# A change to a kernel

A Trainium2 kernel in raw Bass. Each change is traced through the code before it is run; then its result is given, and at the end why.

## The inputs

From the reference program:

~~~python
kernel_name = 'mk_vit_tower_d1_tok_img256_r4_9300f0'
~~~

The reference program's inputs, by name, type and shape:

~~~text
x: float32 [4, 1, 1024, 64]
L0_tok_d_gamma_batched: float32 [1024, 1024]
L0_tok_Wq: float32 [64, 64]
L0_tok_bq: float32 [64]
L0_tok_Wk: float32 [64, 64]
L0_tok_bk: float32 [64]
L0_tok_Wv: float32 [64, 64]
L0_tok_bv: float32 [64]
L0_tok_Wo: float32 [64, 64]
L0_tok_bo: float32 [64]
L0_tok_prelu_a: float32 []
L0_attn_Wx: float32 [64, 128]
L0_attn_bx: float32 [128]
L0_attn_Wbc: float32 [64, 256]
L0_attn_bbc: float32 [256]
L0_attn_Wd: float32 [64, 128]
L0_attn_bd: float32 [128]
L0_attn_Wy: float32 [128, 64]
L0_attn_by: float32 [64]
L0_ffn_gate_w: float32 [64, 16]
L0_ffn_gate_b: float32 [16]
L0_ffn_w1: float32 [16, 64, 128]
L0_ffn_w2: float32 [16, 64, 128]
L0_ffn_w3: float32 [16, 128, 64]
~~~

## The kernel

This version passes the check below. Parts that the changes do not touch are left out, as marked.

~~~python
from contextlib import ExitStack
import concourse.bass as bass
from concourse import mybir
F32 = mybir.dt.float32
BF16 = mybir.dt.bfloat16
I32 = mybir.dt.int32
ALU = mybir.AluOpType
ACT = mybir.ActivationFunctionType
AX_X = mybir.AxisListType.X
PE_ENGINE = mybir.EngineType.PE
SP_ENGINE = mybir.EngineType.SP
P = 128
NB, T, D = 4, 1024, 64
CH = 128
NE, HID = 16, 128
HALVES, UNITS = 2, 4
LAST = UNITS - 1
BH = NB // HALVES
CW = T // 2
JT = T // P
UT = BH * CW // P
TT = UT // BH
STEPS = JT
ALL_STEPS = UNITS * STEPS
DENSE_UNIT = 3
ROUTED_UNITS = (0, 1, 2)
PARTS = len(ROUTED_UNITS)
GB = 4
PAIRS = GB // 2
OWN = NE
OWN_GROUPS = OWN // GB
SHARED = 2 * UT
GROUPS = (OWN + SHARED) // GB
ROUTED = PARTS * GROUPS
def part_of(u):
    return ROUTED_UNITS.index(u)
def part_and_group(n):
    return divmod(n, GROUPS)
SHARED_NO = {n: i for i, n in enumerate(n for n in range(ROUTED) if part_and_group(n)[1] >= OWN_GROUPS)}
SHARED_AT = {i: n for n, i in SHARED_NO.items()}
DENSE = 2 * NE
ALL_GROUPS = ROUTED + DENSE
ALL_PAIRS = ALL_GROUPS // 2
EPS = 1e-5
LAST_TILES = 4
COMBINES = UT // LAST_TILES
D0, X0, B0, C0, SSMCOLS = 0, 128, 256, 384, 512
BK, BQ, BX, BB, BC, BD, PRELU, BO, BY, NVEC = 0, 1, 2, 3, 4, 5, 6, 7, 8, 9
NEG_A, NEG_BO, HALF_BD, NDER = 0, 1, 2, 3
VW, VB, VO, VCOLS = 0, 128, 256, 320
CG = P + 2 * NE
BEAT = {
    "relu": (1, 1), "sq1": (2, 2), "std1": (2, 4), "tanh_table": (6, 4), "turned": (4, 4), "tanh": (14, 6),
    "keep": (15, 11), "half": (21, 21), "sqrt_table": (14, 15), "sq2": (18, 18), "std2": (18, 18), "h": (20, 21),
    "center1": (2, 2), "turn": (5, 6), "d": (7, 7), "x": (8, 8), "b": (10, 12), "c": (12, 14), "out": (15, 16),
    "center2": (16, 17), "turn_h": (21, 19), "count": (24, 21), "owner_row": (28, 14), "prelu": (0, 0),
    "var1": (0, 3), "scale1": (5, 4), "xs": (9, 10), "bx": (11, 12), "scan0": (12, 14), "scan1": (12, 15),
    "read": (13, 15), "residual": (14, 15), "var2": (17, 18), "scale2": (18, 18), "rows2": (18, 1),
    "logits": (19, 18), "mark0": (19, 19), "one0": (22, 19), "mark1": (22, 20), "one1": (22, 21), "place": (26, 24),
    "slots": (26, 24), "spread": (26, 27), "owners": (31, 35), "weights": (24, 22), "dispatch": (4, 22),
}
ROUTING = ("count", "owner_row", "place", "slots", "spread", "owners")
DENSE_WORK = ("dispatch",)
MIX_LAG = 1
MIX_BUFS = 3
PV_LAG = 3
UB = 2 * STEPS
BEATS = UNITS * UB - 2 + PV_LAG + max(last for _, last in BEAT.values()) + 1
FIRST_PROJ_BEAT = 2
PROJ1_BEATS = {5: "V", 7: "K0", 8: "Q0", 9: "K1", 10: "Q1"}
GATE_W_BEAT = 12
SLOT_BUFS = 2
ACT_BUFS = 4
WEIGHTS_AFTER = (-2, -2, -2, -2, 1, 3, 3, 6, 7, 7, 8, 8)
GIVEN_PAIR = 6
FIRST_SPREAD = 8
X_PAIR = 4
FFN_BEAT = 62
FFN_RATES = (4, 4, 0, 1, 1, 0, 2, 1, 1, 0, 2, 0, 1, 0, 1, 0, 0, 0, 1, 2, 1, 2, 4, 0, 3, 0, 1)
POOL_ORDER = ("s0", "s1", "s2", "g0", "g1", "g2")
PIECES = 4
WEIGHT_BUFS = 8
RES_BUFS = 2
SPLIT = 3
LEAD = 2
DENSE_RUNS = (0, 0, 0, 32)
FIRST_TURN = 18
def items():
    order, e = [], 0
    for r, n in enumerate(DENSE_RUNS):
        order += [("dense", k) for k in range(e, e + n)]
        e += n
        if r < PARTS:
            order += [("routed", g) for g in range(r * GROUPS, (r + 1) * GROUPS)]
    return order
ITEMS = items()
ROUTED_POS = [ITEMS.index(("routed", g)) for g in range(ROUTED)]
DENSE_POS = [ITEMS.index(("dense", k)) for k in range(DENSE)]
COMBINE_AFTER = (11, 13, 15, 17, 21, 24)
WARM = 30
def unit_end(u):
    return UB * (u + 1) - 2 + PV_LAG
def due(name, m):
    units = ROUTED_UNITS if name in ROUTING else (DENSE_UNIT,) if name in DENSE_WORK else range(UNITS)
    return [u for u in units if m - unit_end(u) == BEAT[name][u == LAST]]
def scores_at(m):
    step = m // 2 if m % 4 == 2 else (m + 1) // 2
    return [step] if m % 4 in (2, 3) and 0 < step < ALL_STEPS else []
def pv_at(m):
    step = 2 * (m // 4 - 1) + m % 4
    return [step] if m % 4 < 2 and 0 <= step < ALL_STEPS else []
def piece_at(n):
    return n // PIECES - LEAD, n % PIECES
def expert_pieces_at(m):
    k = m - FFN_BEAT
    if not 0 <= k < len(FFN_RATES):
        return []
    first = sum(FFN_RATES[:k])
    return [piece_at(i) for i in range(first, first + FFN_RATES[k])]
def routed_pair(i):
    kind, g = ITEMS[2 * i] if 0 <= i < ALL_PAIRS else ("", 0)
    return g // 2 if kind == "routed" else None
END_AT = tuple(DENSE_POS[(c + 1) * NE - 1] // 2 + 1 for c in range(2))
TURN_AT = (max(END_AT[0] + 1, FIRST_TURN), END_AT[1])
ADD_AT = (TURN_AT[0] + 1, TURN_AT[1])
EARLY_PIECES = sum(len(expert_pieces_at(m)) for m in range(BEATS))
def out_order():
    order = []
    routed = [(u, m) for u in ROUTED_UNITS for m in range(COMBINES)]
    for n in range(ALL_PAIRS + 2):
        order += [part for part, at in zip(routed, COMBINE_AFTER) if at == n]
        if n in ADD_AT:
            order.append((DENSE_UNIT, ADD_AT.index(n)))
    return order
OUT_ORDER = out_order()
def build_layer(nc, xT, dgT, wqk, vecs, wssm, wgate, rows, wvo, wy, w12, w3, out):
    with ExitStack() as ctx:
        def sb(name, shape, dt=F32):
            return ctx.enter_context(nc.sbuf_tensor(name, shape, dt))
        def sem(name):
            return ctx.enter_context(nc.semaphore(name))
        slots_dram = [nc.dram_tensor(f"slots{r}", [GROUPS * GB * P, D], F32).ap() for r in range(PARTS)]
        results_dram = [nc.dram_tensor(f"results{r}", [GROUPS * GB * P, D], F32).ap() for r in range(PARTS)]
# ... lines 144 to 180 left out
        before = sb("before", [P, P], BF16)
# ... lines 182 to 186 left out
        zeros = sb("zeros", [P, 256])
        logits = sb("logits", [P, UT, NE])
        best = sb("best", [P, 2, UT])
        top = sb("top", [P, 2, UT, NE])
# ... lines 191 to 204 left out
        weight = sb("weight", [P, UNITS, UT, 2])
        slots = sb("slots", [P, SLOT_BUFS, 2 * GB, D])
        slots_t = sb("slots_t", [P, 2, 2 * PAIRS, P])
        silu = sb("silu", [P, 2, 2, PAIRS * P])
# ... lines 209 to 211 left out
        nT2 = sb("nT2", [P, CW])
        dispatch = sb("dispatch", [P, 2, UT, NE])
        pick = xs[:, 0, :].bitcast(BF16).rearrange("p (e m) -> p e m", e=NE)
        spare_xs = xs[:, 1, :].bitcast(BF16)
# ... lines 216 to 220 left out
        ring = ctx.enter_context(nc.psum_tensor("ring", [P, 4, CW], F32))
        acc = ctx.enter_context(nc.psum_tensor("acc", [P, CW], F32))
        side = ctx.enter_context(nc.psum_tensor("side", [P, 2, CW], F32))
        turn = ctx.enter_context(nc.psum_tensor("turn", [P, CW], F32))
# ... lines 225 to 249 left out
        slot_done, owner_done = sem("slot_done"), sem("owner_done")
        spread_done, owner_row = sem("spread_done"), sem("owner_row")
        diff_done, half_done = sem("diff_done"), sem("half_done")
        raw_taken, scale_done = sem("raw_taken"), sem("scale_done")
        scattered = [sem(f"scattered{i}") for i in range(PARTS)]
        ld_slots = [sem(f"ld_slots{i}") for i in range(SLOT_BUFS)]
        sturned, sin_done = sem("sturned"), sem("sin_done")
        hid_done, silu_done, act_done = sem("hid_done"), sem("silu_done"), sem("act_done")
        res_done, res_read = sem("res_done"), sem("res_read")
        stored = [sem(f"stored{i}") for i in range(RES_BUFS)]
        gathered = [sem(f"gathered{i}") for i in range(PARTS * COMBINES)]
        x_turned, nT2_done = sem("x_turned"), sem("nT2_done")
        pieces_zeroed, pick_done = sem("pieces_zeroed"), sem("pick_done")
# ... lines 263 to 269 left out
        def unit_of(u):
            return u // 2, u % 2
        def load_of_dg(th, j):
            return ld_dg[4 * th + j // 2]
        def rows_b(b):
            return slice(b * D, (b + 1) * D)
        def slots_bank(i):
            return ring[:, i, :] if i < 2 else acc[:, :]
        result_bank = turn[:, :]
        sum_bank = side[:, 0, 0:CW // 2]
        x_bank = side[:, 0, :]
        given_bank = side[:, 1, :]
        def spread_bank(e):
            if e % 2 == 1:
                return side[:, 1, :]
            return side[:, 0, :] if e < NE // 2 else acc[:, :]
        def turned_sum(c):
            return side[:, 1, 0:GB * D]
        def cg_tiles():
            return side[:, :, 0:2 * CG].rearrange("p k (t c) -> p k t c", c=CG)
        def count_bank(u):
            return turn[:, 0:(UT + 1) * NE]
        def owner_bank(u):
            return turn[0:1, CW - SHARED:CW]
        def own_expert(block):
            return NE - 1 - block
        def hidden_banks(n):
            return ring[:, 2 * (n % 2):2 * (n % 2) + 2, :]
        def tiles(bank):
            return bank.rearrange("p (i d) -> p i d", d=D)
        KQ_ORDER = ("K0", "Q0", "K1", "Q1")
        def kq_bank(hh, name):
            if hh == 0:
                return side[:, 0 if name[0] == "K" else 1, :]
            return {"K0": turn[:, :], "Q0": side[:, 0, :], "K1": side[:, 1, :], "Q1": turn[:, :]}[name]
        def v_bank(hh, c):
            return (turn[:, :], acc[:, :])[c] if hh == 0 else side[:, c, :]
        def kq_part(hh, name):
            c = int(name[1])
            return kq[:, hh, 0 if name[0] == "K" else 1, c * CW:(c + 1) * CW]
        @block.sync
        def _(sp):
            def load_x(hh, c):
                sp.dma_start(xs[:, hh, c * CW:(c + 1) * CW],
                             xT[hh * BH:(hh + 1) * BH, :, c * CW:(c + 1) * CW].rearrange("b d t -> (b d) t")
                             ).then_inc(ld_x[hh][c], 16)
            def load_dg(th, jj):
                sp.dma_start(dg[:, th, 2 * jj:2 * jj + 2, :],
                             dgT[2 * jj * P:(2 * jj + 2) * P, th * CW:(th + 1) * CW]
                             .rearrange("(a p) t -> p a t", p=P)).then_inc(ld_dg[4 * th + jj], 16)
# ... lines 320 to 340 left out
            def load_slots(i):
                r, g = part_and_group(2 * i)
                if g == 0:
                    sp.wait_ge(scattered[r], 16 * 2 * UT)
                if i >= SLOT_BUFS:
                    sp.wait_ge(sturned, i - SLOT_BUFS + 1)
                sp.dma_start(slots[:, i % SLOT_BUFS, :, :],
                             slots_dram[r][g * GB * P:(g + 2) * GB * P, :]
                             .rearrange("(n p) c -> p n c", p=P)).then_inc(ld_slots[i % SLOT_BUFS], 16)
            def load_weights(k):
                r, g = part_and_group(SHARED_AT[k])
                if g == OWN_GROUPS:
                    sp.wait_ge(owner_done, r + 1)
                _, owner = nc.values_load_multi_w_load_instructions(
                    owner_i[0:1, k * GB:(k + 1) * GB], engines=[SP_ENGINE], min_val=0, max_val=NE - 1,
                    skip_runtime_bounds_check_because="the owner of a block is at most NE - 1")
                if k >= WEIGHT_BUFS:
                    sp.wait_ge(hid_done, ROUTED_POS[SHARED_AT[k - WEIGHT_BUFS]] + 1)
                for j in range(GB):
                    sp.dma_start(w12_shared[rows_b(j % 2), k % WEIGHT_BUFS, j // 2, :],
                                 w12[bass.ds(owner[j] * D, D), :]).then_inc(ld_shared[k % WEIGHT_BUFS], 16)
# ... lines 362 to 369 left out
            def out_tiles(u, i0, n_tiles, b):
                hh, c = unit_of(u)
                t0, nt = c * TT + i0 // BH, n_tiles // BH
                sp.dma_start(
                    out[hh * BH + b, t0 * P:(t0 + nt) * P, :].rearrange("(t p) d -> p t d", p=P),
                    h[:, u, i0:i0 + n_tiles, :].rearrange("p (t b) d -> p t b d", b=BH)[:, :, b, :]).then_inc(out_done, 16)
            done = 0
            for u, m in OUT_ORDER:
                if u == DENSE_UNIT:
                    sp.wait_ge(summed, m + 1)
                else:
                    done += 1
                    sp.wait_ge(combined, done)
# ... lines 383 to 386 left out
        def _(pool):
            n = [0]
            def link(ins):
                n[0] += 1
                ins.then_inc(consts_pool, 1)
                pool.wait_ge(consts_pool, n[0])
# ... lines 393 to 401 left out
            link(pool.memset(center_m[D:P, D:P], -1.0 / D))
            link(pool.tensor_tensor(center_m[:, :], center_m[:, :], ident[:, :], ALU.add))
            link(pool.affine_select(out=before[:, :], in_=ones[:, :], compare_op=ALU.is_gt, fill=0.0,
                                    base=0, pattern=[[1, P]], channel_multiplier=-1))
            link(pool.memset(eps[:, :], EPS))
            link(pool.memset(ones16[:, :], 1.0))
            link(pool.memset(first_slot[:, :], 0.0))
            link(pool.memset(chosen[:, UT, :], 0.0))
            link(pool.iota(iota_i[:, :], [[-1, NE]], NE, 0))
            link(pool.tensor_copy(rank_of[:, :], iota_i[:, :]))
            link(pool.iota(iota_i[:, :], [[P, NE]], 0, P))
            pool.tensor_copy(block_at[:, :], iota_i[0:SHARED, :]).then_inc(consts, 1)
            pool.wait_ge(kq_proj, 4 * HALVES)
            pool.wait_ge(v_proj, 2 * HALVES)
            pool.memset(pieces[:, :, :, :], 0.0).then_inc(pieces_zeroed, 1)
            link(pool.tensor_copy(ident_b[:, :], ident[:, :]))
            link(pool.memset(pick[:, :, :], 1.0))
            for b in range(BH):
                half = pick[:, :, rows_b(b)]
                link(pool.affine_select(out=half, in_=half, compare_op=ALU.is_ge, fill=0.0,
                                        base=-D * b, pattern=[[-SPLIT, NE], [0, D]], channel_multiplier=1))
                link(pool.affine_select(out=half, in_=half, compare_op=ALU.is_ge, fill=0.0,
                                        base=D * b + SPLIT - 1, pattern=[[SPLIT, NE], [0, D]], channel_multiplier=-1))
            pool.nop().then_inc(pick_done, 1)
            def scatter(u):
                r = part_of(u)
                pool.wait_ge(zeroed, 16 * PARTS)
                pool.wait_ge(norm_done[1], u + 1)
                pool.wait_ge(slot_done, r + 1)
                for i in range(UT):
                    for k in range(2):
                        pool.indirect_dma_start(
                            out=slots_dram[r], out_offset=bass.IndirectOffsetOnAxis(ap=slot_i[:, r, k, i:i + 1], axis=0),
                            in_=n2[:, u % 2, i, :], in_offset=None).then_inc(scattered[r], 16)
            def gather(u):
                r = part_of(u)
                for i in range(RES_BUFS):
                    pool.wait_ge(stored[i], 16 * ((r + 1) * GROUPS // 2 // RES_BUFS))
                for i in range(UT):
                    for k in range(2):
                        pool.indirect_dma_start(
                            out=back_v[:, r, i, k, :], out_offset=None, in_=results_dram[r],
                            in_offset=bass.IndirectOffsetOnAxis(ap=slot_i[:, r, k, i:i + 1], axis=0)
                        ).then_inc(gathered[r * COMBINES + i // LAST_TILES], 16)
            for name in POOL_ORDER:
                u = int(name[1])
                if name[0] == "s":
                    scatter(u)
                else:
                    gather(u)
        @block.scalar
        def _(s):
            def take_kq(hh, name):
                n = 4 * hh + KQ_ORDER.index(name)
                s.wait_ge(kq_proj, n + 1)
                col = BK if name[0] == "K" else BQ
                s.activation(kq_part(hh, name), kq_bank(hh, name), ACT.Identity, bias=vec[:, col:col + 1]).then_inc(kq_done, 1)
            def relus(u):
                s.wait_ge(pv_done, (u + 1) * STEPS)
                if u >= 1:
                    s.wait_ge(c_done, u)
                if u >= 2:
                    s.wait_ge(h2_done, u - 1)
                s.activation(hT[:, u % 2, :], acc[:, :], ACT.Relu, bias=vec[:, BO:BO + 1]).then_inc(relu_done, 1)
                s.activation(relu_neg[:, :], acc[:, :], ACT.Relu, scale=-1.0, bias=der[:, NEG_BO:NEG_BO + 1]).then_inc(relu_done, 1)
            def norm_squares(which, u):
                s.wait_ge(cen_done[which], u + 1)
                if which == 0 and u >= 1:
                    s.wait_ge(var_done[1], u)
                if which == 1:
# ... lines 472 to 474 left out
                rows_ = (turn[:, :], n2[:, u % 2].rearrange("p i d -> p (i d)"))[which]
                if u == LAST:
                    s.activation(squares[:, :, :].rearrange("p i d -> p (i d)"), rows_, ACT.Square).then_inc(squared[which], 1)
                    return
                for i in range(UT):
                    last = s.activation(squares[:, i, :], rows_[:, i * D:(i + 1) * D], ACT.Square, accum_out=stats[:, which, 0, i:i + 1])
                last.then_inc(var_done[which], 1)
            def take_raw(u):
                s.wait_ge(cen_done[1], u + 1)
                if u >= 2:
                    s.wait_ge(scattered[part_of(u - 2)], 16 * 2 * UT)
                s.activation(n2[:, u % 2].rearrange("p (k t b) d -> p k t (b d)", k=2, b=BH), cg_tiles()[:, :, :, 0:P],
                             ACT.Copy).then_inc(raw_taken, 1)
            def norm_std(which, u):
                s.wait_ge(var_done[which], u + 1)
                s.activation(stats[:, which, 1, :], stats[:, which, 0, :], ACT.Sqrt, scale=1.0 / D,
                             bias=eps[:, 0:1]).then_inc(std_done[which], 1)
            def scale_rows(u):
                s.wait_ge(scale_done, u + 1)
                s.wait_ge(raw_taken, u + 1)
                for i in range(UT):
                    last = s.activation(n2[:, u % 2, i, :], n2[:, u % 2, i, :], ACT.Copy, scale=stats[:, 1, 2, i:i + 1])
                last.then_inc(norm_done[1], 1)
            def load_table(u, n, func):
                s.activation(spare[:, 4 * u + n:4 * u + n + 1], eps[:, :], func)
            def take_turned(u):
                s.wait_ge(turned, u + 1)
                s.activation(nT[:, :], turn[:, :], ACT.Copy).then_inc(nT_done, 1)
            def take_d(u):
                s.wait_ge(d_done, u + 1)
                if u >= 1:
                    s.wait_ge(wy_done, u)
                    s.wait_ge(scan_done, 2 * u)
                s.activation(tnh[:, :, :], side[:, :, :], ACT.Tanh, scale=0.5, bias=der[:, HALF_BD:HALF_BD + 1]).then_inc(tanh_done, 1)
                s.wait_ge(tanh_done, u + 1)
                s.activation(drive[:, :, :], tnh[:, :, :], ACT.Copy, scale=0.5, bias=0.5).then_inc(sig_done, 1)
            def take_keep(u):
                s.activation(keep[:, :, :], tnh[:, :, :], ACT.Copy, scale=-0.5, bias=0.5).then_inc(keep_done, 1)
            def take_h(u):
                s.wait_ge(h2_done, u + 1)
                s.activation(h[:, u].rearrange("p i d -> p (i d)"), side[:, 1, :], ACT.Copy).then_inc(h_done, 1)
            def take_x(u):
                s.wait_ge(x_turned, 1)
                s.activation(nT2[:, :], x_bank, ACT.Copy).then_inc(nT2_done, 1)
            def take_given():
                s.wait_ge(given_turned, 1)
                s.activation(given_t[:, :], given_bank, ACT.Copy).then_inc(given_done, 1)
            def take_sum(c):
                s.wait_ge(res_done, DENSE_POS[(c + 1) * NE - 1] + 1)
                s.activation(sum_t[:, c, :], sum_bank, ACT.Copy).then_inc(sum_done, 1)
            def half_tanhs(u):
                s.wait_ge(diff_done, u + 1)
                s.activation(half_tanh[:, u], diff[:, u], ACT.Tanh, scale=0.5).then_inc(half_done, 1)
            def take_slots(i):
                s.wait_ge(sturned, i + 1)
                if i >= 2:
                    s.wait_ge(hid_done, ROUTED_POS[2 * (i - 2) + 1] + 1)
                s.activation(slots_t[:, i % 2].rearrange("p n c -> p (n c)"), slots_bank(i), ACT.Copy).then_inc(sin_done, 1)
            def silus(n):
                s.wait_ge(hid_done, n + 1)
                if n >= 2:
                    s.wait_ge(act_done, n - 1)
                s.activation(silu[:, n % 2], hidden_banks(n)[:, :, 0:PAIRS * P], ACT.Silu).then_inc(silu_done, 1)
            def take_result(i):
                s.wait_ge(res_done, ROUTED_POS[2 * i + 1] + 1)
                if i >= RES_BUFS:
                    s.wait_ge(stored[i % RES_BUFS], 16 * (i // RES_BUFS))
                s.activation(res[:, i % RES_BUFS].rearrange("p n d -> p (n d)"), result_bank, ACT.Copy).then_inc(res_read, 1)
                r, g = part_and_group(2 * i)
                s.wait_ge(res_read, i + 1)
                s.dma_start(results_dram[r][g * GB * P:(g + 2) * GB * P, :]
                            .rearrange("(n p) d -> p n d", p=P), res[:, i % RES_BUFS]).then_inc(stored[i % RES_BUFS], 16)
            def expert_piece(i, piece):
                if piece == 0 and routed_pair(i + 1) is not None:
                    take_slots(routed_pair(i + 1))
                if piece in (1, 2) and 0 <= i < ALL_PAIRS:
                    silus(2 * i + piece - 1)
                if piece == 1 and i == X_PAIR:
                    take_x(DENSE_UNIT)
                if piece == 1 and i == GIVEN_PAIR:
                    take_given()
                if piece == 3:
                    if routed_pair(i - 1) is not None:
                        take_result(routed_pair(i - 1))
                    if i in END_AT:
                        take_sum(END_AT.index(i))
# ... lines 561 to 569 left out
            for m in range(BEATS):
# ... lines 571 to 587 left out
                for u in due("rows2", m):
                    if u < LAST:
                        scale_rows(u)
                for u in due("tanh_table", m):
# ... lines 592 to 607 left out
        def _(pe):
            def warm_up(n):
                for i in range(n):
                    pe.matmul(ring[:, 0, 0:P], ones[:, :], ones[:, :], start=True, stop=True)
            def project_kq(hh, name):
# ... lines 613 to 615 left out
                if hh == 0 and c == 1:
                    pe.wait_ge(kq_done, 1 if name == "K1" else 2)
                if hh == 1 and name == "K0":
                    pe.wait_ge(v_done, 1)
# ... lines 620 to 623 left out
                pe.wait_ge(ld_x[hh][c], 16)
                w0 = 0 if name[0] == "K" else P
                pe.matmul(kq_bank(hh, name), wqk_sb[:, w0:w0 + P], xs[:, hh, c * CW:(c + 1) * CW],
                          start=True, stop=True).then_inc(kq_proj, 1)
            def project_v(hh, c):
                pe.wait_ge(wv_done, 2 if c == 0 else 3)
                if hh == 1:
                    pe.wait_ge(kq_done, 4)
                pe.wait_ge(ld_x[hh][c], 16)
                for j in range(JT // 2):
                    x0 = c * CW + j * P
                    mm = pe.matmul(v_bank(hh, c)[:, j * P:(j + 1) * P], xs[:, hh, x0:x0 + P], wv[:, :], start=True, stop=True)
                mm.then_inc(v_proj, 1)
# ... lines 637 to 666 left out
            def center1(u):
                pe.wait_ge(prelu_done, u + 1)
                if u == 0:
                    pe.wait_ge(kq_done, 8)
                else:
                    pe.wait_ge(nT_done, u)
                if u >= 2:
# ... lines 674 to 679 left out
            def turn_norm(u):
                pe.wait_ge(norm_done[0], u + 1)
                rows_ = n1[:, :, :].rearrange("p (t b) d -> p t (b d)", b=BH)
                for t in range(TT):
                    mm = pe.transpose(turn[:, t * P:(t + 1) * P], rows_[:, t, :], ident[:, :])
                mm.then_inc(turned, 1)
            def product(col, done):
                for b in range(BH):
                    mm = pe.matmul(side[:, b, :], wssm_sb[rows_b(b), col:col + CH], nT[rows_b(b), :], start=True, stop=True)
                mm.then_inc(done, 1)
            def product_d(u):
                pe.wait_ge(nT_done, u + 1)
                if u == 0:
                    pe.wait_ge(ld_small, 64)
                    pe.wait_ge(kq_done, 8)
                    pe.wait_ge(gate_w_done, 1)
                else:
                    pe.wait_ge(logits_done, u)
                    pe.wait_ge(h_done, u)
                product(D0, d_done)
            def product_x(u):
                pe.wait_ge(tanh_done, u + 1)
                product(X0, x_done)
            def product_b(u):
                pe.wait_ge(xs_done, u + 1)
                product(B0, b_done)
            def product_c(u):
                pe.wait_ge(bx_done, u + 1)
                product(C0, c_done)
            def ssm_out(u):
                pe.wait_ge(read_done, u + 1)
                for b in range(BH):
                    mm = pe.matmul(side[rows_b(b), 0, :], wy_sb[:, :], read[:, b, :], start=True, stop=True)
                mm.then_inc(wy_done, 1)
            def center2(u):
                pe.wait_ge(hT2_done, u + 1)
                for t in range(TT):
                    mm = pe.matmul(side[:, t // 2, t % 2 * CG:(t % 2 + 1) * CG], hT[:, u % 2, t * P:(t + 1) * P], cg[:, :],
                                   start=True, stop=True)
                mm.then_inc(cen_done[1], 1)
            def turn_h(u):
                pe.wait_ge(raw_taken, u + 1)
                pe.wait_ge(logits_done, u + 1)
                for t in range(TT):
                    mm = pe.transpose(side[:, 1, t * P:(t + 1) * P], hT[:, u % 2, t * P:(t + 1) * P], ident[:, :])
                mm.then_inc(h2_done, 1)
            def count(u):
                r = part_of(u)
                pe.wait_ge(chosen_done, r + 1)
# ... lines 729 to 741 left out
            def owner_rows(u):
                r = part_of(u)
                pe.wait_ge(spread_done, r + 1)
                pe.wait_ge(count_read, r + 1)
                if r == PARTS - 1:
                    pe.wait_ge(*turn_free[0])
                    turn_free[0] = (owner_done, PARTS)
                pe.matmul(owner_bank(u), owner_col[0:SHARED, :], ident[0:SHARED, 0:SHARED],
                          start=True, stop=True).then_inc(owner_row, 1)
            owner = {}
            turn_free = [(nT_done, UNITS)]
            def turn_slots(i):
                if i == 0:
                    pe.wait_ge(mixed_done, ALL_STEPS - 1)
                if i == 2:
                    pe.wait_ge(relu_done, 2 * UNITS)
                pe.wait_ge(ld_slots[i % SLOT_BUFS], 16 * (i // SLOT_BUFS + 1))
                if i >= 3:
                    pe.wait_ge(sin_done, i)
                for q in range(2 * PAIRS):
                    mm = pe.transpose(slots_bank(i)[:, q * P:(q + 1) * P],
                                      slots[:, i % SLOT_BUFS, 2 * q:2 * q + 2, :].rearrange("p n d -> p (n d)"), ident[:, :])
                mm.then_inc(sturned, 1)
            def turn_x(u):
                pe.wait_ge(norm_done[1], u + 1)
                pe.wait_ge(logits_done, u + 1)
                rows_ = n2[:, u % 2].rearrange("p (t b) d -> p t (b d)", b=BH)
                for t in range(TT):
                    mm = pe.transpose(x_bank[:, t * P:(t + 1) * P], rows_[:, t, :], ident[:, :])
                mm.then_inc(x_turned, 1)
# ... lines 772 to 816 left out
            def turn_given():
                pe.wait_ge(dispatch_done, 1)
                pe.wait_ge(h_done, UNITS)
                pe.wait_ge(pick_done, 1)
                for t in range(TT):
                    mm = pe.matmul(given_bank[:, t * P:(t + 1) * P], pieces[:, t].rearrange("p b c -> p (b c)"), ident_b[:, :],
                                   start=True, stop=True)
                mm.then_inc(given_turned, 1)
            def spread_gate(e):
                pe.wait_ge(given_done, 1)
                pe.wait_ge(nT2_done, 1)
                if e >= 2:
                    pe.wait_ge(weighed_done, e - 1)
                if e == NE // 2:
                    pe.wait_ge(sin_done, ROUTED // 2)
                pe.matmul(spread_bank(e), pick[:, e, :], given_t[:, :], start=True, stop=True).then_inc(spread_out, 1)
            def hidden_dense(p):
                c, e = divmod(ITEMS[p][1], NE)
                if c == 0:
                    pe.wait_ge(weighed_done, e + 1)
                pe.wait_ge(act_done, p - 1)
                cols = slice(c * PAIRS * P, (c + 1) * PAIRS * P)
                for part in range(2):
                    for b in range(BH):
                        x = weighed[rows_b(b), e, cols] if part else nT2[rows_b(b), cols]
                        mm = pe.matmul(hidden_banks(p)[:, b, part * PAIRS * P:(part + 1) * PAIRS * P],
                                       w12_sb[rows_b(b), e, part * HID:(part + 1) * HID], x, start=True, stop=True)
                mm.then_inc(hid_done, 1)
            def result_dense(p):
                c, e = divmod(ITEMS[p][1], NE)
                if c == 0 and e == 0:
                    pe.wait_ge(weighed_done, NE // 2)
                if c == 1 and e == 0:
                    pe.wait_ge(sum_done, 1)
                pe.wait_ge(act_done, p + 1)
                for b in range(BH):
                    mm = pe.matmul(sum_bank[rows_b(b), :], w3_sb[:, e * D:(e + 1) * D], act[:, p % ACT_BUFS, b, :],
                                   start=e == 0, stop=e == NE - 1)
                mm.then_inc(res_done, 1)
            def turn_sum(c):
                pe.wait_ge(sum_done, c + 1)
                if c == 1:
                    pe.wait_ge(summed, 1)
                for t in range(PAIRS):
                    mm = pe.transpose(turned_sum(c)[:, t * P:(t + 1) * P], sum_t[:, c, t * P:(t + 1) * P], ident[:, :])
                mm.then_inc(sum_turned, 1)
            def expert_piece(i, piece):
                if piece in (0, 1) and 0 <= i < ALL_PAIRS:
                    p = 2 * i + piece
                    if ITEMS[p][0] == "routed":
                        for q in range(PAIRS):
                            hidden(p, q)
                    else:
                        hidden_dense(p)
                if piece == 0 and i == X_PAIR:
                    turn_x(DENSE_UNIT)
                if piece == 0 and i == GIVEN_PAIR:
                    turn_given()
                if piece in (0, 1) and 0 <= 2 * (i - FIRST_SPREAD) < NE:
                    spread_gate(2 * (i - FIRST_SPREAD) + piece)
                if piece == 2 and 1 <= i <= ALL_PAIRS:
                    for p in (2 * i - 2, 2 * i - 1):
                        (result if ITEMS[p][0] == "routed" else result_dense)(p)
                if piece == 3:
                    if routed_pair(i + 2) is not None:
                        turn_slots(routed_pair(i + 2))
                    if i in TURN_AT:
                        turn_sum(TURN_AT.index(i))
# ... lines 885 to 893 left out
            for m in range(BEATS):
# ... lines 895 to 913 left out
                for u in due("count", m):
                    count(u)
                for u in due("owner_row", m):
                    owner_rows(u)
                for u in due("center2", m):
                    center2(u)
                for u in due("turn_h", m):
                    turn_h(u)
                for u in due("center1", m):
                    center1(u)
# ... lines 924 to 940 left out
        def _(dve):
            steps = [0]
            def link(ins):
                steps[0] += 1
                ins.then_inc(dve_step, 1)
                dve.wait_ge(dve_step, steps[0])
            def row_of(r, n):
                return r[:, :].unsqueeze(1).broadcast_to([P, n, r.shape[1]])
            def take_v(hh, c):
                dve.wait_ge(v_proj, 2 * hh + c + 1)
                dve.tensor_tensor(v[:, hh, c * JT // 2:(c + 1) * JT // 2].rearrange("p j b d -> p (j b) d"),
                                  tiles(v_bank(hh, c)), row_of(row_v, JT), ALU.add).then_inc(v_done, 1)
            def mix(step):
                u, j = divmod(step, STEPS)
                if u < 2 and j % 2 == 0:
                    dve.wait_ge(load_of_dg(u, j), 16)
                dve.wait_ge(scores_done, step + 1)
                if step >= MIX_BUFS:
                    dve.wait_ge(pv_done, step - MIX_BUFS + 1)
                r = 2 * (step % 2)
                dve.tensor_tensor(mixed[:, step % MIX_BUFS], ring[:, r:r + 2, :],
                                  dg[:, u % 2, j, :].unsqueeze(1).broadcast_to([P, BH, CW]), ALU.mult).then_inc(mixed_done, 1)
            def prelu(u):
                dve.wait_ge(relu_done, 2 * u + 2)
                dve.scalar_tensor_tensor(out=hT[:, u % 2, :], in0=relu_neg[:, :], scalar=der[:, NEG_A:NEG_A + 1],
                                         in1=hT[:, u % 2, :], op0=ALU.mult, op1=ALU.add).then_inc(prelu_done, 1)
            def norm_var(which, u):
                dve.wait_ge(squared[which], 1)
                dve.tensor_reduce(stats[:, which, 0, :], squares[:, :, :], AX_X, ALU.add).then_inc(var_done[which], 1)
            def norm_scale(which, u):
                dve.wait_ge(std_done[which], u + 1)
                if which == 1:
                    if u >= 1:
                        dve.wait_ge(norm_done[1], u)
                    dve.reciprocal(stats[:, 1, 2, :], stats[:, 1, 1, :]).then_inc(scale_done, 1)
                    if u == LAST:
                        dve.wait_ge(scale_done, u + 1)
                        dve.wait_ge(raw_taken, u + 1)
# ... lines 979 to 986 left out
            def ssm_xs(u):
                dve.wait_ge(x_done, u + 1)
                dve.wait_ge(sig_done, u + 1)
                dve.scalar_tensor_tensor(out=drive[:, :, :], in0=side[:, :, :], scalar=vec[:, BX:BX + 1], in1=drive[:, :, :],
                                         op0=ALU.add, op1=ALU.mult).then_inc(xs_done, 1)
            def ssm_bx(u):
                dve.wait_ge(b_done, u + 1)
                dve.wait_ge(xs_done, u + 1)
                dve.scalar_tensor_tensor(out=drive[:, :, :], in0=side[:, :, :], scalar=vec[:, BB:BB + 1], in1=drive[:, :, :],
                                         op0=ALU.add, op1=ALU.mult).then_inc(bx_done, 1)
            def ssm_scan(u, b):
                dve.wait_ge(bx_done, u + 1)
                dve.wait_ge(keep_done, u + 1)
                if u >= 2:
                    dve.wait_ge(read_done, u - 1)
                start = 0.0 if u % 2 == 0 else state[:, b, 0, CW - 1:CW]
                dve.tensor_tensor_scan(state[:, b, u % 2, :], keep[:, b, :], drive[:, b, :], start,
                                       ALU.mult, ALU.add).then_inc(scan_done, 1)
            def ssm_read(u):
                dve.wait_ge(c_done, u + 1)
                dve.wait_ge(scan_done, 2 * u + 2)
                dve.scalar_tensor_tensor(out=read[:, :, :], in0=side[:, :, :], scalar=vec[:, BC:BC + 1],
                                         in1=state[:, :, u % 2, :], op0=ALU.add, op1=ALU.mult).then_inc(read_done, 1)
            def residual(u):
                dve.wait_ge(wy_done, u + 1)
                dve.scalar_tensor_tensor(out=hT[:, u % 2, :], in0=side[:, 0, :], scalar=vec[:, BY:BY + 1], in1=hT[:, u % 2, :],
                                         op0=ALU.add, op1=ALU.add).then_inc(hT2_done, 1)
            def take_logits(u):
                dve.wait_ge(cen_done[1], u + 1)
                dve.wait_ge(scale_done, u + 1)
                for k in range(2):
                    i = slice(k * UT // 2, (k + 1) * UT // 2)
                    raw = cg_tiles()[:, k, :, P:CG].rearrange("p t (b e) -> p t b e", b=BH)
                    scale = stats[:, 1, 2, i].rearrange("p (t b) -> p t b", b=BH).unsqueeze(3).broadcast_to([P, UT // 4, BH, NE])
                    link(dve.tensor_tensor(logits[:, i, :].rearrange("p (t b) e -> p t b e", b=BH), raw, scale, ALU.mult))
                dve.tensor_tensor(logits[:, :, :], logits[:, :, :], row_of(row, UT), ALU.add).then_inc(logits_done, 1)
            full = [P, UT, NE]
            def choose_marks(u, k):
                if k == 0:
                    dve.wait_ge(logits_done, u + 1)
                link(dve.tensor_reduce(best[:, k], logits[:, :, :], AX_X, ALU.max))
                link(dve.tensor_tensor(mark[:, :, :], logits[:, :, :], best[:, k].unsqueeze(2).broadcast_to(full), ALU.is_equal))
                link(dve.tensor_tensor(mark[:, :, :], mark[:, :, :], rank_of[:, :].unsqueeze(1).broadcast_to(full), ALU.mult))
            def choose_one(u, k):
                link(dve.tensor_reduce(r_b[:, k], mark[:, :, :], AX_X, ALU.max))
                link(dve.tensor_tensor(top[:, k], mark[:, :, :], r_b[:, k].unsqueeze(2).broadcast_to(full), ALU.is_equal))
                if k == 0:
                    link(dve.scalar_tensor_tensor(out=logits[:, :, :], in0=top[:, 0], scalar=-3e38, in1=logits[:, :, :],
                                                  op0=ALU.mult, op1=ALU.add))
                    return
                if u != DENSE_UNIT:
                    if part_of(u) >= 1:
                        dve.wait_ge(count_done, part_of(u))
                    dve.tensor_tensor(chosen[:, 0:UT, :], top[:, 0], top[:, 1], ALU.add).then_inc(chosen_done, 1)
                dve.tensor_tensor(diff[:, u], best[:, 0], best[:, 1], ALU.subtract).then_inc(diff_done, 1)
            def place(u):
                n = UT * NE
                dve.wait_ge(count_done, part_of(u) + 1)
                ranks = count_bank(u)[:, 0:n].rearrange("p (i e) -> p i e", e=NE)
                link(dve.tensor_scalar(n_int[:, :], count_bank(u)[:, n:n + NE], 1.0, float(P - 1), ALU.max, ALU.add))
                link(dve.tensor_scalar(n_int[:, :], n_int[:, :], -P, None, ALU.bitwise_and))
                link(dve.tensor_tensor_scan(first_slot[:, 1:NE], ones16[:, 1:NE], n_int[:, 0:NE - 1], 0.0, ALU.mult, ALU.add))
                link(dve.scalar_tensor_tensor(out=slot[:, :, :], in0=ranks, scalar=float(P),
                                              in1=first_slot[:, :].unsqueeze(1).broadcast_to(full), op0=ALU.is_ge, op1=ALU.mult))
                dve.scalar_tensor_tensor(out=slot[:, :, :], in0=ranks, scalar=-float(P), in1=slot[:, :, :],
                                         op0=ALU.add, op1=ALU.add).then_inc(count_read, 1)
            def give_slots(u):
                r = part_of(u)
                dve.wait_ge(count_read, r + 1)
                link(dve.tensor_tensor(found[:, :, :, :], top[:, :, :, :],
                                       slot[:, :, :].unsqueeze(1).broadcast_to([P, 2, UT, NE]), ALU.mult))
                link(dve.tensor_reduce(slot_f[:, :, :], found[:, :, :, :], AX_X, ALU.add))
                dve.scalar_tensor_tensor(out=slot_i[:, r], in0=r_b[:, :, :], scalar=float(P), in1=slot_f[:, :, :],
                                         op0=ALU.mult, op1=ALU.add).then_inc(slot_done, 1)
            def spread(u):
                r = part_of(u)
                link(dve.tensor_tensor(is_past[:, :], first_slot[0:SHARED, :], block_at[:, :], ALU.is_le))
                if r >= 1:
                    dve.wait_ge(owner_row, r)
                dve.tensor_reduce(owner_col[:, :], is_past[:, :], AX_X, ALU.add).then_inc(spread_done, 1)
            def owners(u):
                r = part_of(u)
                dve.wait_ge(owner_row, r + 1)
                of_part = owner_i[:, r * SHARED:(r + 1) * SHARED]
                link(dve.tensor_scalar(of_part, owner_bank(u), -1.0, None, ALU.add))
                dve.tensor_scalar(of_part, of_part, NE - 1, None, ALU.bitwise_and).then_inc(owner_done, 1)
            def weights(u):
                dve.wait_ge(half_done, u + 1)
                for k in range(2):
                    link(dve.tensor_scalar(weight[:, u, :, k], half_tanh[:, u], 0.5 - k, 0.5, ALU.mult, ALU.add))
            def gated(n):
                dve.wait_ge(silu_done, n + 1)
                if n >= ACT_BUFS:
                    dve.wait_ge(res_done, n - ACT_BUFS + 1)
                dve.tensor_tensor(act[:, n % ACT_BUFS], hidden_banks(n)[:, :, PAIRS * P:2 * PAIRS * P], silu[:, n % 2],
                                  ALU.mult).then_inc(act_done, 1)
            def dispatches(u):
                for k in range(2):
                    link(dve.tensor_tensor(dispatch[:, k], top[:, k], weight[:, u, :, k].unsqueeze(2).broadcast_to(full), ALU.mult))
                link(dve.tensor_tensor(dispatch[:, 0], dispatch[:, 0], dispatch[:, 1], ALU.add))
                dve.wait_ge(pieces_zeroed, 1)
                rest, left = (dispatch[:, k].rearrange("p (t b) e -> p t b e", b=BH) for k in range(2))
                high, mid, low = (pieces[:, :, :, n:SPLIT * NE:SPLIT] for n in range(SPLIT))
                link(dve.tensor_copy(high, rest))
                link(dve.tensor_tensor(left, rest, high, ALU.subtract))
                link(dve.tensor_copy(mid, left))
                dve.tensor_tensor(low, left, mid, ALU.subtract).then_inc(dispatch_done, 1)
            def weigh(e):
                dve.wait_ge(spread_out, e + 1)
                dve.wait_ge(mixed_done, ALL_STEPS)
                dve.wait_ge(nT2_done, 1)
                dve.tensor_tensor(weighed[:, e, :], spread_bank(e), nT2[:, :], ALU.mult).then_inc(weighed_done, 1)
            def add_sum(c):
                i = slice(c * GB, (c + 1) * GB)
                dve.wait_ge(sum_turned, c + 1)
                dve.wait_ge(h_done, DENSE_UNIT + 1)
                dve.tensor_tensor(h[:, DENSE_UNIT, i], h[:, DENSE_UNIT, i], tiles(turned_sum(c)), ALU.add).then_inc(summed, 1)
            def expert_piece(i, piece):
                if piece in (0, 1) and 0 <= 2 * (i - FIRST_SPREAD) < NE:
                    weigh(2 * (i - FIRST_SPREAD) + piece)
                if piece in (2, 3) and 0 <= i < ALL_PAIRS:
                    gated(2 * i + piece - 2)
                if piece == 1:
                    for c, at in enumerate(COMBINE_AFTER):
                        if at == i:
                            combine(*divmod(c, COMBINES))
                if piece == 3 and i in ADD_AT:
                    add_sum(ADD_AT.index(i))
            def combine(r, m):
                u = ROUTED_UNITS[r]
                i = slice(m * LAST_TILES, (m + 1) * LAST_TILES)
                dve.wait_ge(gathered[r * COMBINES + m], 16 * 2 * LAST_TILES)
                dve.wait_ge(h_done, u + 1)
                got = back_v[:, r, i]
                link(dve.tensor_tensor(got, got, weight[:, u, i, :].unsqueeze(3).broadcast_to([P, LAST_TILES, 2, D]), ALU.mult))
                link(dve.tensor_tensor(h[:, u, i], h[:, u, i], got[:, :, 0, :], ALU.add))
                dve.tensor_tensor(h[:, u, i], h[:, u, i], got[:, :, 1, :], ALU.add).then_inc(combined, 1)
            dve.wait_ge(ld_vec, 16)
            link(dve.tensor_scalar(der[:, NEG_A:NEG_BO + 1], vec[:, PRELU:BO + 1], -1.0, None, ALU.mult))
            dve.tensor_scalar(der[:, HALF_BD:HALF_BD + 1], vec[:, BD:BD + 1], 0.5, None, ALU.mult).then_inc(der_done, 1)
            dve.wait_ge(der_done, 1)
            dve.wait_ge(wvo_done, 1)
            dve.wait_ge(consts_pool, 3)
            dve.tensor_copy(wv[0:D, 0:D], acc[0:D, 0:D]).then_inc(wv_done, 1)
            dve.tensor_copy(wv[D:P, D:P], acc[D:P, 0:D]).then_inc(wv_done, 1)
            dve.tensor_copy(row_v[:, :], acc[:, D:2 * D]).then_inc(wv_done, 1)
            dve.wait_ge(wv_done, 3)
            take_v(0, 0)
            dve.wait_ge(consts, 1)
            for m in range(BEATS):
                if m >= MIX_LAG and (m - MIX_LAG) % 2 == 0 and m - MIX_LAG < 2 * ALL_STEPS:
                    mix((m - MIX_LAG) // 2)
                if m == FIRST_PROJ_BEAT:
                    take_v(0, 1)
                if m in PROJ1_BEATS and PROJ1_BEATS[m] == "V":
                    take_v(1, 0)
                    take_v(1, 1)
                if m == GATE_W_BEAT:
                    dve.wait_ge(cg_done, 1)
                    dve.tensor_copy(gate_w[:, :], side[:, 0, 0:2 * NE]).then_inc(gate_w_done, 1)
                for u in due("place", m):
                    place(u)
                for u in due("slots", m):
                    give_slots(u)
                for u in due("spread", m):
                    spread(u)
                for u in due("owners", m):
                    owners(u)
                for u in due("weights", m):
                    weights(u)
                for u in due("dispatch", m):
                    dispatches(u)
                if LAST in due("var2", m):
                    norm_var(1, LAST)
                for u in due("scale2", m):
                    norm_scale(1, u)
                for u in due("logits", m):
                    take_logits(u)
                for k in range(2):
                    for u in due(f"mark{k}", m):
                        choose_marks(u, k)
                    for u in due(f"one{k}", m):
                        choose_one(u, k)
                for u in due("prelu", m):
                    prelu(u)
                if LAST in due("var1", m):
                    norm_var(0, LAST)
                for u in due("scale1", m):
                    norm_scale(0, u)
                for u in due("xs", m):
                    ssm_xs(u)
                for u in due("bx", m):
                    ssm_bx(u)
                for b in range(BH):
                    for u in due(f"scan{b}", m):
                        ssm_scan(u, b)
                for u in due("read", m):
                    ssm_read(u)
                for u in due("residual", m):
                    residual(u)
                for n, piece in expert_pieces_at(m):
                    expert_piece(n, piece)
            for piece_no in range(EARLY_PIECES, (LEAD + ALL_PAIRS + 2) * PIECES):
                expert_piece(*piece_at(piece_no))
def kernel(**inputs):
    import numpy as np
    import concourse.bacc as bacc
    from concourse.bass_utils import run_bass_kernel_spmd as run
    def a(name):
        return np.asarray(inputs[name])
    def both(m):
        return np.concatenate([m, m], axis=0)
    def diagonal(m):
        z = np.zeros_like(m)
        return np.concatenate([np.concatenate([m, z], axis=1), np.concatenate([z, m], axis=1)], axis=0)
    wbc, bbc = a("L0_attn_Wbc"), a("L0_attn_bbc")
    n = wbc.shape[1] // 2
    wqk = np.concatenate([diagonal(a("L0_tok_Wk")), diagonal(a("L0_tok_Wq"))], axis=1)
    wssm = both(np.concatenate([a("L0_attn_Wd"), a("L0_attn_Wx"), wbc[:, :n], wbc[:, n:]], axis=1))
    vecs = np.stack([both(a("L0_tok_bk")), both(a("L0_tok_bq")), a("L0_attn_bx"), bbc[:n], bbc[n:], a("L0_attn_bd"),
                     np.broadcast_to(a("L0_tok_prelu_a"), (P,)), both(a("L0_tok_bo")), both(a("L0_attn_by"))], axis=1)
    wv_t = a("L0_tok_Wv").T
    wvo = np.concatenate([wv_t, wv_t, np.broadcast_to(a("L0_tok_bv")[:, None], (D, P)), a("L0_tok_Wo")], axis=1)
    w12 = np.concatenate([a("L0_ffn_w1"), a("L0_ffn_w2")], axis=2).reshape(NE * D, 2 * HID)
    arrays = {
        "xT": a("x").reshape(NB, T, D).transpose(0, 2, 1),
        "dgT": a("L0_tok_d_gamma_batched").T,
        "wqk": wqk, "vecs": vecs, "wssm": wssm, "wgate": diagonal(a("L0_ffn_gate_w")),
        "rows": np.broadcast_to(a("L0_ffn_gate_b"), (P, NE)),
        "wvo": wvo, "wy": a("L0_attn_Wy"), "w12": w12,
        "w3": a("L0_ffn_w3").transpose(1, 0, 2).reshape(HID, -1),
# ... lines 1218 to 1220 left out
    args = [nc.dram_tensor(k, m.shape, mybir.dt.from_np(m.dtype), kind="ExternalInput").ap() for k, m in arrays.items()]
    out = nc.dram_tensor("out", (NB, T, D), F32, kind="ExternalOutput").ap()
# ... lines 1223 to 1226 left out
~~~

## The check

Each version is built for the chip and then run in the instruction-level simulator with its race detector on. The run must end, and the outputs must be finite and agree with the reference within bounds. A version can fail by a data race, a semaphore race, a deadlock, NaN or inf, wrong values, a read of memory that it has not written, or a refusal by the build. The simulator fills memory that was never written with NaN and refuses most reads of bytes that still belong to an earlier tile.

## Change 1, to the kernel above

~~~diff
--- before.py
+++ after.py
@@ -53,11 +53,11 @@
     "relu": (1, 1), "sq1": (2, 2), "std1": (2, 4), "tanh_table": (6, 4), "turned": (4, 4), "tanh": (14, 6),
     "keep": (15, 11), "half": (21, 21), "sqrt_table": (14, 15), "sq2": (18, 18), "std2": (18, 18), "h": (20, 21),
     "center1": (2, 2), "turn": (5, 6), "d": (7, 7), "x": (8, 8), "b": (10, 12), "c": (12, 14), "out": (15, 16),
-    "center2": (16, 17), "turn_h": (21, 19), "count": (24, 21), "owner_row": (28, 14), "prelu": (0, 0),
+    "center2": (16, 17), "turn_h": (21, 19), "count": (24, 24), "owner_row": (30, 28), "prelu": (0, 0),
     "var1": (0, 3), "scale1": (5, 4), "xs": (9, 10), "bx": (11, 12), "scan0": (12, 14), "scan1": (12, 15),
     "read": (13, 15), "residual": (14, 15), "var2": (17, 18), "scale2": (18, 18), "rows2": (18, 1),
-    "logits": (19, 18), "mark0": (19, 19), "one0": (22, 19), "mark1": (22, 20), "one1": (22, 21), "place": (26, 24),
-    "slots": (26, 24), "spread": (26, 27), "owners": (31, 35), "weights": (24, 22), "dispatch": (4, 22),
+    "logits": (19, 18), "mark0": (19, 19), "one0": (22, 19), "mark1": (22, 20), "one1": (22, 21), "place": (27, 26),
+    "slots": (28, 26), "spread": (28, 26), "owners": (33, 31), "weights": (24, 22), "dispatch": (4, 22),
 }
 ROUTING = ("count", "owner_row", "place", "slots", "spread", "owners")
 DENSE_WORK = ("dispatch",)
@@ -102,7 +102,8 @@
     return UB * (u + 1) - 2 + PV_LAG
 def due(name, m):
     units = ROUTED_UNITS if name in ROUTING else (DENSE_UNIT,) if name in DENSE_WORK else range(UNITS)
-    return [u for u in units if m - unit_end(u) == BEAT[name][u == LAST]]
+    last = ROUTED_UNITS[-1] if name in ROUTING else LAST
+    return [u for u in units if m - unit_end(u) == BEAT[name][u == last]]
 def scores_at(m):
     step = m // 2 if m % 4 == 2 else (m + 1) // 2
     return [step] if m % 4 in (2, 3) and 0 < step < ALL_STEPS else []
@@ -429,6 +430,8 @@
                 pool.wait_ge(norm_done[1], u + 1)
                 pool.wait_ge(slot_done, r + 1)
                 for i in range(UT):
+                    if i == UT // 2:
+                        pool.wait_ge(scattered[r], 16 * UT)
                     for k in range(2):
                         pool.indirect_dma_start(
                             out=slots_dram[r], out_offset=bass.IndirectOffsetOnAxis(ap=slot_i[:, r, k, i:i + 1], axis=0),
@@ -438,6 +441,8 @@
                 for i in range(RES_BUFS):
                     pool.wait_ge(stored[i], 16 * ((r + 1) * GROUPS // 2 // RES_BUFS))
                 for i in range(UT):
+                    if i == UT // 2:
+                        pool.wait_ge(gathered[r * COMBINES], 16 * UT)
                     for k in range(2):
                         pool.indirect_dma_start(
                             out=back_v[:, r, i, k, :], out_offset=None, in_=results_dram[r],
@@ -1144,12 +1149,6 @@
                 if m == GATE_W_BEAT:
                     dve.wait_ge(cg_done, 1)
                     dve.tensor_copy(gate_w[:, :], side[:, 0, 0:2 * NE]).then_inc(gate_w_done, 1)
-                for u in due("place", m):
-                    place(u)
-                for u in due("slots", m):
-                    give_slots(u)
-                for u in due("spread", m):
-                    spread(u)
                 for u in due("owners", m):
                     owners(u)
                 for u in due("weights", m):
@@ -1184,6 +1183,12 @@
                     ssm_read(u)
                 for u in due("residual", m):
                     residual(u)
+                for u in due("place", m):
+                    place(u)
+                for u in due("slots", m):
+                    give_slots(u)
+                for u in due("spread", m):
+                    spread(u)
                 for n, piece in expert_pieces_at(m):
                     expert_piece(n, piece)
             for piece_no in range(EARLY_PIECES, (LEAD + ALL_PAIRS + 2) * PIECES):
~~~

### Trace

1. The diff, hunk by hunk.
 - `BEAT`: `count` (24,24), `owner_row` (30,28), `place` (27,26), `slots` (28,26), `spread` (28,26), `owners` (33,31). These set the issue position on PE and DVE of work on `turn`, `slot`, `first_slot`, `slot_i`, `owner_col` and `owner_i`.
 - `due`: for `ROUTING` names the second number now applies to unit 2, not unit 3.
 - `scatter`: at i = 4 a wait on `scattered[r]` ≥ 16*UT.
 - `gather`: at i = 4 a wait on `gathered[r * COMBINES]` ≥ 16*UT.
 - The DVE beat loop: `place`, `slots`, `spread` move from before `owners` to after `residual`.

2. Constants. BH = 2, CW = 512, JT = 8, UT = 2*512/128 = 8, TT = 4, STEPS = 8, UB = 16. unit_end(u) = 16(u+1)+1, so 17, 33, 49, 65. COMBINES = 8/4 = 2, LAST_TILES = 4. SHARED = 16, GROUPS = (16+16)/4 = 8, ROUTED = 24.

3. Which beats result? Under the old `due`, routed units never equalled LAST, so the first number held for all three. The old beats of unit 2 were count 73, place, slots and spread 75, owner_row 77, owners 80. The new ones are count 73, place, slots and spread 75, owner_row 77, owners 80. For unit 2 nothing moves except order within beat 75. For units 0 and 1: count 41 and 57, place 44 and 60 (were 43 and 59), slots and spread 45 and 61, owner_row 47 and 63, owners 50 and 66. BEATS uses max(last): the old maximum was owners' 35, the new one is 31.

4. Does a smaller BEATS lose work? Old BEATS = 4*16-2+3+35+1 = 101; new = 97. The highest due beat must stay under 97: owners at 80, `half` 65+21 = 86, `turn_h` 84, `h` 86, `weights` and `dispatch` 87, `one1` 86. The FFN pieces run from beat 62 over 27 rates, that is to beat 88. EARLY_PIECES sums the same 27 rates. Nothing is truncated, and pieces after the loop start at the same index.

5. The scatter wait. Before i = 4 the pool has issued 4*2 = 8 DMAs on `scattered[r]`, each +16, so 128. The wait is 16*UT = 128. It is reachable from already issued DMAs, and only those increments can meet it, since the later eight are issued after. It demands all eight in full, so partial counts from several in flight cannot pass it falsely. Readers still wait for 16*2*UT = 256 in `load_slots` and `take_raw`, unchanged.

6. The gather wait. `gathered[r * COMBINES + i // LAST_TILES]`: i = 0..3 increments index 2r by 8*16 = 128, and i = 4..7 increments 2r+1. The wait at i = 4 names 2r and 128 = 16*UT. It is met exactly. `combine(r, 0)` waits 16*2*4 = 128 on the same semaphore; two waiters on one semaphore without a clear conflict in nothing. The pool queue stalls longer, but the order s0 s1 s2 g0 g1 g2 depends on nothing behind it: `g0` already needs `stored`, which rises on ACT from `take_result`.

7. Could the pool stall make a cycle? The scatter DMAs need only data already ready at issue (`norm_done[1]`, `slot_done`, `zeroed`). Their completion depends on no engine, so the wait ends by itself.

8. DVE order for unit 0. place at beat 44 waits `count_done` ≥ 1, and PE's `count(0)` is issued at beat 41, needing `chosen_done` from `one1` at beat 17+22 = 39. That is earlier on DVE. spread at 45 needs only `place`; `owner_row` at 47 on PE waits `spread_done` ≥ 1 and `count_read` ≥ 1; DVE `owners` at 50 waits `owner_row` ≥ 1. Each producer lies at an earlier beat. Unit 1 repeats this at 57, 60, 61, 63, 66.

9. Now the turn bank: who uses it between count and place? `center1(u)` of a later unit writes `turn` (its beat is 2 from unit_end: 35, 51, 67), transposes of `turn_norm` at unit_end+5 (38, 54, and 71 for unit 3), and `take_turned` at +4 relative... The unit 0 routing window on turn is beats 41 to 50; unit 1's `center1` is 35 and its `turned` waits follow at 37. `turn_norm(1)` is issued at 38, before count at 41, and `center1(2)` at 51 comes after owners at 50. Unit 1: count 57, owners 66, `center1(3)` at 67. The windows close one beat short.

10. That `turned` beat of 4 against `turn` of 5 needs checking: does ACT take `nT` before the transpose is issued? `take_turned(u)` waits `turned`, and ACT simply blocks; the next ACT work that PE needs for `turn_norm(1)` precedes it. These entries are unchanged. count's own wait on `nT_done` is among the left-out lines.

11. Question: does `center1(2)` at 51 wait for `owners(0)` at 50? The printed part waits `nT_done` ≥ 2, then `if u >= 2:` goes unprinted. Its likely subject is `owner_done`, reached at `owners(0)` on beat 50, before DVE needs `center1(2)` (`scale1` at 49+5 = 54). If it is that wait, it closes regardless of beat: PE waits at 51, and DVE reaches `owners(0)` at 50 without needing PE's beat 51.

12. Does the move within the beat open a DVE/PE cycle? At beat 44 DVE's items before place: unit 1's `scan0` is 33+12 = 45, `xs` 42, `bx` 44. `bx(1)` needs `b_done` from PE at `b` 43. At 45: `scan0`, `scan1`, then slots and spread. At 46 `read(1)` needs PE `c` at 45. No PE wait before beat 47 requires spread. At beat 75 for unit 2, DVE first runs unit 3's work (65+10 = 75): `xs(3)`, needing PE `x` at 73 and `sig_done`, then place.

13. At beat 75 does PE need place before it can supply `xs(3)`? PE order at 73 includes `product_x(3)` and `count(2)`; `owner_rows(2)` at 77 waits `spread_done` ≥ 3, issued at 75. `product_b(3)` at 77 waits `xs_done` at 75. Both are met. The expert pieces at beat 75 (k = 13, rate 1) come after place as before.

14. `turn` for unit 2: `owner_rows(2)` waits `turn_free[0]`, initially `(nT_done, 4)`, unless a left-out line, such as `count` at PE beat 73, replaced it. `turn_norm(3)` is at 71, so `nT_done` reaches 4 on ACT without unit 2's routing. The beats of unit 2 are those of the passing order.

15. Shared DVE buffers: `top`, `r_b`, `best`, `logits`. `give_slots(0)` at 45 reads `top` and `r_b`; the next writer is `choose_one(1, 0)` at 33+22 = 55. For unit 1, slots are at 61 and `choose_one(2, 0)` is at 49+22 = 71. For unit 2, slots run at 75; `choose_one(3, 0)` has beat 65+19 = 84. `first_slot` is read by `spread(0)` at 45 before `place(1)` at 60; `slot` likewise. `chosen` is rewritten at 55 behind `count_done`. DVE same-engine order: `place` ends in `count_read`, and `give_slots` waits for it. `spread` reads `first_slot` after the linked scan.

16. `spread(1)` waits `owner_row` ≥ 1 before rewriting `owner_col`, PE beat 47, well before 61. `slot_i[:, r]` is per part. `owner_i` slices are per part, read by SP behind `owner_done`.

17. Scatter lateness against `take_raw(u)`, which waits `scattered[u-2]`: `take_raw(2)` is placed near 49+16..19, and `slot_done` for unit 0 arrives at beat 45. `take_raw(3)` needs part 1, whose slots are at 61, near 81. The pool needs `norm_done[1]` ≥ 1 and 2, both earlier (scale and rows beats of units 0 and 1). ACT never waits on a later beat's work.

18. Early FFN from beat 62: turn_slots(0) waits on `ld_slots[0]`, that is on `scattered[0]`, then `slot_done` at 45. The load of shared weights waits `owner_done` at 50. Part 1's owners at 66 and part 2's at 80 feed pair 6 (part 0 spans pairs 0 to 3, part 1 pairs 4 to 7, shared weights in pair 6). The pieces reach about 41 by beat 88, so pair 6 − LEAD work comes near beat 80, after 66. Part 2, pair 8, starts at piece 40, at beat 88, after slots at 75. No inversion appears.

19. Weighing. Unit 2's beats are reproduced exactly, units 0 and 1 slip by at most three beats, and each slip ends before the next user of `turn`. The new pool waits name counts that exactly match DMAs already issued. The riskiest access is `owners(0)` reading `turn` at beat 50 against `center1(2)` at 51; its closing wait falls partly in left-out lines, while the printed order keeps it free of a cycle. The forecast is a pass.

Verdict before the run: it passes the check (chance of passing: 83 in 100).

### Result

The version passed the check. It also gave the right result on a Trainium2 chip.

## Why change 1 passed

A near version deadlocked:

~~~text
DeadlockException: Deadlock detected!
simulate(): machine quiescent with 9 timeline(s) still parked — deadlock:
  Core 0: PE waits for DVE, DVE waits for PE.
  Core 0: PE is stuck at I-2044 (EventSemaphore, just before kernel.py:819): owner_done (Sem175) is 2 and must be >= 3. DVE I-3614 (TensorScalarPtr, kernel.py:1077) would add 1, but comes 2 instructions after I-3610, where DVE is stuck.
  Core 0: DVE is stuck at I-3610 (TensorScalarPtr, kernel.py:1017): wy_done (Sem166) is 3 and must be >= 4. PE I-2056 (Matmult, kernel.py:717) would add 1, but comes 10 instructions after I-2044, where PE is stuck.
[cut]
~~~

From that version to this one:

~~~diff
--- before.py
+++ after.py
@@ -1150,4 +1150,6 @@
                     dve.wait_ge(cg_done, 1)
                     dve.tensor_copy(gate_w[:, :], side[:, 0, 0:2 * NE]).then_inc(gate_w_done, 1)
+                for u in due("owners", m):
+                    owners(u)
                 for u in due("weights", m):
                     weights(u)
@@ -1188,6 +1190,4 @@
                 for u in due("spread", m):
                     spread(u)
-                for u in due("owners", m):
-                    owners(u)
                 for n, piece in expert_pieces_at(m):
                     expert_piece(n, piece)
~~~

The fragile place is DVE beat 80. With `unit_end(2)` = 49 and `unit_end(3)` = 65, `owners(2)` falls due at 49 + 31 and `residual(3)` at 65 + 15, so only program order inside the beat separates them. Here `for u in due("owners", m)` comes before the residual loop, so `owner_done` can reach 3 before DVE waits on `wy_done`.

The near version puts that loop after `spread`, hence after `residual`. Its message shows the cycle. DVE is stuck at I-3610, needing `wy_done` 4, with the `owner_done` increment I-3614 behind it. PE is stuck at I-2044, needing `owner_done` 3, with `ssm_out`'s matmul I-2056 behind it.

The PE wait is in a left-out line. Likely it is the `turn` bank's guard, `turn_free[0] = (owner_done, PARTS)`, taken by `result`: piece 18 of the schedule, `expert_piece(2, 2)`, falls in beat 80, before `ssm_out(3)` at 81.

The deciding rule comes from the code and the message: DVE runs its stream in order, so an increment behind a blocked wait cannot release the engine that must satisfy that wait. `place`, `slots` and `spread` can move later because unit 2 has them at beat 75, five beats before that residual. The Pool waits match exactly the eight DMAs already issued: 8 × 16 = 128.

The trace in hindsight. The forecast was right, though the riskiest place was missed: the trace never compared `owners(2)` with `residual(3)` at beat 80. Steps 3 and 14 come nearest, finding unit 2's beats unchanged; step 13 checks the moved work at beat 75 soundly, except for its "(k = 13, rate 1)": `FFN_RATES[13]` is 0, so no expert piece runs in that beat.

Step 18 is false: "The pieces reach about 41 by beat 88" should be 32, the sum of `FFN_RATES`. "Part 2, pair 8, starts at piece 40, at beat 88" is false: piece 40 runs after the beat loop. "part 2's at 80 feed pair 6" is false: part 2's shared groups start at pair 10.

Step 17's "ACT never waits on a later beat's work" is false as stated: step 10 itself has `take_turned` at +4 wait for `turn_norm` at +5. Step 11 guessed at a left-out `center1` wait, and step 10's ACT ordering was a guess. The pass settles that neither blocks this schedule in the simulator.

To carry over. When work is moved within one beat of an in-order engine, list everything else due in that same beat and check, for each blocking wait there, whether the engine that must satisfy it is itself waiting on an increment now placed behind it.
